# A change to a kernel

A Trainium2 kernel in raw Bass. Each change is traced through the code before it is run; then its result is given, and at the end why.

## The inputs

From the reference program:

~~~python
kernel_name = 'mk_conv_preact_d4_conv_nhwc768_r4_c496a2'
~~~

The reference program's inputs, by name, type and shape:

~~~text
x: float32 [16, 14, 14, 192]
L0_conv_Wx: float32 [576, 192]
L0_conv_bx: float32 [576]
L0_conv_Wh: float32 [576, 192]
L0_conv_bh: float32 [576]
L0_conv_Wp: float32 [192, 192]
L1_conv_qkv_w: float32 [192, 576]
L1_conv_qkv_b: float32 [576]
L1_conv_proj_w: float32 [192, 192]
L1_conv_proj_b: float32 [192]
L1_conv_rel_pos_h: float32 [31, 16]
L1_conv_rel_pos_w: float32 [31, 16]
L2_conv_gate_w: float32 [8, 192]
L2_conv_fc1_w: float32 [8, 512, 192]
L2_conv_fc1_b: float32 [8, 512]
L2_conv_fc2_w: float32 [8, 192, 512]
L2_conv_fc2_b: float32 [8, 192]
L2_conv_w1_w: float32 [512, 192]
L2_conv_w1_b: float32 [512]
L2_conv_w3_w: float32 [512, 192]
L2_conv_w3_b: float32 [512]
L2_conv_w2_w: float32 [192, 512]
L2_conv_w2_b: float32 [192]
L3_conv_qkv_w: float32 [576, 192]
L3_conv_qkv_b: float32 [576]
L3_conv_proj_w: float32 [192, 192]
L3_conv_proj_b: float32 [192]
L3_conv_rel_pos_h: float32 [27, 16]
L3_conv_rel_pos_w: float32 [27, 16]
~~~

## The kernel

This version passes the check below. Parts that the changes do not touch are left out, as marked.

~~~python
import numpy as np
import concourse.bass as bass
from concourse import mybir
from contextlib import ExitStack
f32, f32r = mybir.dt.float32, mybir.dt.float32r
bf16, fp16 = mybir.dt.bfloat16, mybir.dt.float16
ALU = mybir.AluOpType
ACT = mybir.ActivationFunctionType
AXIS = mybir.AxisListType
B, H, W, C = 16, 14, 14, 192
T = H * W
N = B * T
CP, CB = 96, 2
HEADS, HD = 12, 16
PAIRS = HEADS // 2
# ... lines 16 to 18 left out
TB = 2 * T
NT = N // TB
TH = T // 2
# ... lines 22 to 35 left out
    def sb(self, name, shape, dt=f32):
        return self.stack.enter_context(self.nc.sbuf_tensor(f"{self.tag}_{name}", shape, dt))
    def ps(self, name, banks=1):
        return self.stack.enter_context(self.nc.psum_tensor(f"{self.tag}_{name}", [128, banks, 512], f32))
    def sem(self, name):
        self.sems.append(self.nc.alloc_semaphore(f"{self.tag}_{name}"))
        return self.sems[-1]
class GroupNorm:
    CHUNK = 4
    def __init__(self, s, x, xh, xl, place=None, in_psum=None, moments=None, taken=None, avg=None, loads=True):
# ... lines 46 to 93 left out
    def load_x(self, sp, x_dram, chunks=None):
# ... lines 95 to 155 left out
        cols = slice(b * T, (b + 1) * T)
# ... lines 157 to 186 left out
    def scalar(self, act, var_sums, between=None):
# ... lines 188 to 194 left out
        for b in range(B):
            if self.moments is not None and b % self.CHUNK == 0:
                act.wait_ge(self.x_chunk[b // self.CHUNK], 16 * CB)
            for k in range(CB):
                cols = slice(b * T, (b + 1) * T)
                act.activation(self.xh[:CP, k, cols], self.x(k, cols), ACT.Identity, scale=self.rstd[:, k, b:b + 1],
                               bias=self.shift[:, k, b:b + 1]).then_inc(self.xh_ready, 1)
# ... lines 202 to 207 left out
    def tile(self, dve, x, n, added):
        dve.wait_ge(added, 2 * n + 2)
        for b in (2 * n, 2 * n + 1):
            for k, width in enumerate(self.widths):
                dve.bn_stats(self.stats[:width, k, b, :], x(k, slice(b * T, (b + 1) * T))).then_inc(self.chan, 1)
        dve.wait_ge(self.chan, 4 * n + 4)
        for b in (2 * n, 2 * n + 1):
            for k, width in enumerate(self.widths):
                dve.bn_aggr(self.moments[:width, k, b, :], self.stats[:width, k, b, :]).then_inc(self.ready, 1)
# ... lines 217 to 223 left out
        last = pe.matmul(out, w(k), x(k), start=start and n == 0, stop=stop and n == len(terms) - 1)
    return last
def gru_inputs(nc, x_in, group_avg, x_sb, xh, xl, wx_dram, gates_in, cand_in, ahead):
    ROWS_X = CP + 2
    with Scope(nc, "gi") as s:
# ... lines 229 to 232 left out
        ps = s.ps("ps", 4)
# ... lines 234 to 244 left out
        with nc.Block() as block:
# ... lines 246 to 262 left out
            def _(pe):
# ... lines 264 to 266 left out
                for n in range(NT):
                    norm.await_images(pe, 2 * n + 2)
                    cols = slice(n * TB, (n + 1) * TB)
                    for j in range(6):
# ... lines 271 to 277 left out
                        for k in range(CB):
                            rows = CP if k else ROWS_X
# ... lines 280 to 289 left out
                def tile(n):
                    for j in range(4):
                        g = n * 4 + j
                        act.wait_ge(summed, n * 6 + j + 1)
                        act.activation(part(n, j, 0), view(ps[:, (n * 6 + j) % 4, :TB]), ACT.Copy, scale=HSCALE).then_inc(p0, 1)
                        if g >= 1:
                            middle(g - 1)
# ... lines 297 to 304 left out
                def tile(n):
                    for j in range(4):
                        g = n * 4 + j
                        dve.wait_ge(p0, g + 1)
                        if g >= 3:
                            dve.wait_ge(p2, g - 2)
                        dve.scalar_tensor_tensor(view(rest[:, g % 3, :]), view(ps[:, (n * 6 + j) % 4, :TB]), HSCALE, part(n, j, 0),
                                                 ALU.mult, ALU.subtract).then_inc(r1, 1)
                    for j in range(4, 6):
                        dve.wait_ge(summed, n * 6 + j + 1)
                        dve.tensor_copy(cand_in[:, :, j - 4, 2 * n:2 * n + 2], view(ps[:, (n * 6 + j) % 4, :TB])).then_inc(cand_ready, 1)
# ... lines 316 to 318 left out
def gru(nc, gates_in, cand_in, state, w, bhn, ident32, wo_dram, wo, ahead):
    with Scope(nc, "gru") as s:
# ... lines 321 to 330 left out
        reset, keep, rn, cand, tn, kept = (s.sb(n, [128, 2, 2 * B]) for n in names)
# ... lines 332 to 337 left out
        wo_in, wo_padded, wo_high, wo_low = (s.sem(n) for n in ("wo_in", "wo_padded", "wo_high", "wo_low"))
# ... lines 339 to 349 left out
        with nc.Block() as block:
# ... lines 351 to 465 left out
            def _(pool):
# ... lines 467 to 471 left out
                for t in range(T):
# ... lines 473 to 478 left out
                    pool.tensor_tensor(hp[:, 1 - b, KEPT_LOW, :], kept[:, b, :], hp[:, 1 - b, KEPT_HIGH, :], ALU.subtract).then_inc(kept_low, 1)
# ... lines 480 to 492 left out
def gru_out(nc, state, wo, x_sb, x_dram, stored, moments, w_raw, w_parts, xh):
    PARTS = 3
    with Scope(nc, "go") as s:
# ... lines 496 to 498 left out
        ps = s.ps("ps", 4)
        high, low, summed, added = (s.sem(n) for n in ("high", "low", "summed", "added"))
# ... lines 501 to 506 left out
        with nc.Block() as block:
            @block.sync
            def _(sp):
                for n in range(NT):
                    sp.wait_ge(added, 2 * n + 2)
# ... lines 512 to 524 left out
            def _(pe):
                for n in range(NT):
                    pe.wait_ge(low, n + 1)
                    for m in range(CB):
                        i = 2 * n + m
                        if i >= 4:
                            pe.wait_ge(added, i - 3)
# ... lines 532 to 534 left out
            def _(pool):
                for n in range(NT):
# ... lines 537 to 539 left out
                    pool.tensor_tensor(part(sl, n), whole(n), part(sh, n).bitcast(f32), ALU.subtract).then_inc(low, 1)
                pool.wait_ge(w_high, 2)
                pool.tensor_tensor(wl[:, :, :, :], w_raw[0][:, :, :, :], wh[:, :, :, :].bitcast(f32), ALU.subtract).then_inc(w_low, 1)
                pool.tensor_tensor(wvl[:, :, :], w_raw[1][:, :, :], wvh[:, :, :].bitcast(f32), ALU.subtract).then_inc(w_low, 1)
            @block.vector
            def _(dve):
# ... lines 546 to 548 left out
                for n in range(NT):
                    for m in range(CB):
# ... lines 551 to 553 left out
                        dve.scalar_tensor_tensor(x, ps[:CP, i % 4, :TB], 1.0 / HSCALE, x, ALU.mult, ALU.add).then_inc(added, 1)
# ... lines 555 to 557 left out
def gru_layer(nc, ins, x_in, y_out, x_sb, x_stored, moments, ahead):
    with Scope(nc, "l0") as s:
# ... lines 560 to 568 left out
        with Scope(nc, "l0s") as s2:
            state = s2.sb("state", [128, T + 1, 2, B])
            wo = [s2.sb(n, [128, 2, CB, CP], f32r) for n in ("wo_high", "wo_low")]
# ... lines 572 to 580 left out
CHUNKS = ((0, 128), (128, 64))
# ... lines 582 to 595 left out
QUADS = HEADS // 4
ROWS = 106
Q_ROWS, REL_ROWS = 2, 50
AT_REL = 4 * N
AT_W = AT_REL + 2 * 28 * 56
AT_WO = AT_W + 2 * (QUADS * CB * 128 + CB * C)
AT_Q = AT_WO + 2 * QUADS * C
AT_K, AT_V = AT_Q + 2 * N, AT_Q + 4 * N
AT_AVG = AT_V + 1728
AT_AVERAGES = AT_REL
VW = HD + 1
AT_QKA = AT_V + 2 * B * HEADS * VW
AT_QKB = AT_QKA + 2 * N
AT_VS = AT_QKB + 2 * N
ATTENTION = AT_VS + T + TH
class Ahead:
# ... lines 612 to 617 left out
    def weights(self):
        at, parts = AT_W, []
        for dims in ((QUADS, CB, 128), (CB, C)):
            for part in range(2):
                parts.append(self.place(at, *dims, dt=f32r))
                at += int(np.prod(dims))
# ... lines 624 to 633 stand in the diff
    EIGHT = B // 2 * T // 2
    PARTS = 4
    EACH = B // PARTS
    with Scope(nc, tag) as s:
        arena = Arena(nc, s, f"{tag}_arena", ATTENTION)
        padded = ahead.get("xh") if ahead else None
        xh, xl = arena.place(0, CB, N, dt=f32r) if padded is None else padded, arena.place(2 * N, CB, N, dt=f32r)
        p32 = arena.place(0, 4, 2, TB)
        rel_tiles = arena.place(2 * N, N, dt=f32r)
        o_stage = [arena.place(at + half * (N // 2), N // 2) for at in (N, 3 * N, AT_QKB) for half in range(2)]
        o_full = [arena.place(at, N) for at in (2 * N, AT_QKB + N)]
        x_raw, q = arena.place(AT_Q, CB, N) if x_here is None else x_here, arena.place(AT_Q, 2, N, dt=f32r)
        rel_h0, rel_w0 = arena.place(AT_Q, N, dt=f32r), arena.place(AT_Q + N, N, dt=f32r)
        k = arena.place(AT_K, 2, N, dt=f32r)
        v = arena.place(AT_V, 2 * B, HEADS, VW)
        qk_a, qk_b = arena.place(AT_QKA, 2, N, dt=f32r), arena.place(AT_QKB, 2, N, dt=f32r)
        w_raw, at = [], AT_QKB
# ... lines 651 to 653 left out
        xy = arena.place(AT_QKA, CB, N)
        spread = arena.place(AT_W, 2, EIGHT)
        wo = arena.place(AT_WO, 2, CB, CP)
        rh, rl = arena.place(AT_REL, 28, 56, dt=f32r), arena.place(AT_REL + 28 * 56, 28, 56, dt=f32r)
        at = AT_W
# ... lines 659 to 664 left out
        w_split[:len(w_ahead)] = w_ahead
        wh, wl, wvh, wvl = w_split
        const, small = arena.place(AT_VS, T + TH), s.sb("small", [128, CB + 1])
# ... lines 668 to 674 stand in the diff
                         avg=ahead["avg"] if ahead else None, loads=x_here is None)
        mean_sums, var_sums, source_sums = ps[:CP, 0, :CB * B], ps[:CP, 1, :CB * B], ps[:, 2, :2 * B]
        if kept is not None:
            tile_stats = arena.place(AT_V, CB, B, 6)
            new_moments = Moments(s, kept, tile_stats, (CP, CP))
        ident_ready, q_padded, pad_ready, row_ready = s.sem("ident_ready"), s.sem("q_padded"), s.sem("pad_ready"), s.sem("row_ready")
        wo_in, filled, weights_in, rel_in, const_in, x_in_again = s.sem("pick_in"), s.sem("filled"), s.sem("weights_in"), s.sem("rel_in"), s.sem("const_in"), s.sem("x_in_again")
# ... lines 682 to 687 left out
        quarter_in = [s.sem(f"quarter{n}_in") for n in range(PARTS)]
        s_summed, mx_ready, mh_ready, ml_ready = (s.sem(n) for n in "s_summed mx_ready mh_ready ml_ready".split())
        x_ready, x_copied, t_summed, p_ready = (s.sem(n) for n in "x_ready x_copied t_summed p_ready".split())
# ... lines 691 to 697 stand in the diff
        def rel_tile(r):
            quad, j = divmod(r, REL)
            return (rel_h0, rel_w0)[j // 7] if quad == 0 else rel_tiles
# ... lines 701 to 705 left out
        def rel_bank(r):
            return REL0_BANK + r % 2 if r < REL else R_BANK
        def rel_sums(r):
            return ps[:56, rel_bank(r), :448].rearrange("p (u b w) -> p u b w", u=2, b=B)
        rel_of_step = {2 * B * quad + at: REL * (quad + 1) + j for quad in range(QUADS - 1) for j, at in enumerate(REL_STEPS)}
# ... lines 711 to 715 left out
        def last_order(item, value):
            for n in range(2 * NT - 3):
                item(NT + 3 + n)
# ... lines 719 to 724 stand in the diff
                if ahead is None or x_here is not None:
                    sp.dma_start(const[:, :], ins["attention_const"]).then_inc(const_in, 16)
                def load_weights():
# ... lines 728 to 731 left out
                if ahead is not None:
                    if x_here is None:
# ... lines 734 to 736 left out
                    if x_here is None:
                        norm.load_x(sp, x_in, (2, 3))
                elif given is None:
# ... lines 740 to 747 left out
                sp.dma_start(wo[:, :, :, :], ins[tag + "_wo"]).then_inc(wo_in, 16)
                def store_qk(quad, half, terms=range(5)):
                    sp.wait_ge(item_low, NT * quad + 4 * half + 4)
                    cols = slice(half * N // 2, (half + 1) * N // 2)
                    for n in terms:
                        rows, term, part = ((slice(0, 128), 0, 0), (slice(0, 64), 1, 1), (slice(64, 128), 1, 0),
                                            (slice(0, 64), 2, 0), (slice(64, 128), 2, 1))[n]
                        sp.dma_start(qk_dram[quad, rows, term, cols].bitcast(f32), qk_of(quad)[rows, part, cols].bitcast(f32)).then_inc(qk_stored[quad], 16)
# ... lines 756 to 760 left out
                def load(p, part, piece):
                    quad, at = divmod(p, 2)
                    cols = slice(part * EACH * T, (part + 1) * EACH * T)
                    if piece == 0:
                        if p == 0:
                            sp.wait_ge(filled, 2)
                        else:
                            sp.wait_ge(t_summed, B * (p - 1) + EACH * (part + 1))
# ... lines 769 to 775 left out
                    dst, row, src = ((q, Q_ROWS, qk[0]), (k, Q_ROWS, qk[1]), (q, REL_ROWS, rel), (q, 0, k[ROWS:ROWS + 2]))[piece]
                    rows = 2 if piece == 3 else src.shape[0]
                    sp.dma_start(dst[row:row + rows, :, cols].bitcast(f32), src[:, :, cols].bitcast(f32)).then_inc(quarter_in[part], 16)
                def eighth(h):
                    return o_stage[h // 2][:, h % 2 * EIGHT:(h % 2 + 1) * EIGHT]
                def store_sums(h):
                    sp.wait_ge(o_kept, 4 * h + 4)
                    sp.dma_start(sums_dram[h].rearrange("(j n) -> j n", j=4), o_stage[h // 2][HD:128:32, h % 2 * EIGHT:(h % 2 + 1) * EIGHT]).then_inc(sums_stored, 16)
                def load_sums(h):
# ... lines 785 to 788 left out
                def store_reciprocals(h):
                    sp.wait_ge(rec_ready, h + 1)
                    sp.dma_start(rec_dram[h].rearrange("(c n) -> c n", n=32), sums[:, :]).then_inc(rec_stored, 16)
                def load_spread(h):
                    sp.wait_ge(rec_stored, 16 * (h + 1))
                    if h < 2:
                        sp.wait_ge(spread_zero, 1)
                    else:
                        sp.wait_ge(divided, h - 1)
                    for j in range(4):
                        row = rec_dram[h].rearrange("(j n) -> j n", j=4)[j:j + 1, :].to_broadcast([HD, EIGHT])
                        sp.dma_start(spread[32 * j:32 * j + HD, h % 2, :], row).then_inc(spread_in[h % 2], 16)
                def pack(h):
                    p, half = divmod(h, 2)
                    if h == 0:
                        sp.wait_ge(rel_stored, 64 * QUADS)
                    sp.wait_ge(divided, h + 1)
# ... lines 806 to 813 stand in the diff
                    if i < IMAGES and p + 1 < PAIRS and part >= 0:
                        load(p + 1, part, piece)
                    if i < IMAGES and p > 0 and part < 0:
                        load(p, (b + B - EACH - 1) // LOADS, (b + B - EACH - 1) % LOADS)
                    if i % 5 == 3 and i < 50:
                        store_qk(2, i // 25, [i // 5 % 5])
# ... lines 820 to 838 stand in the diff
                store_rel(0, 0)
                store_rel(0, 1)
                if x_stored is not None:
                    sp.wait_ge(x_stored, 16 * NT)
                for part in range(PARTS):
                    for piece in range(LOADS):
                        load(0, part, piece)
                for half in range(2):
# ... lines 847 to 863 stand in the diff
                    sp.wait_ge(extra_in, 16 * len(extra))
            @block.gpsimd
            def _(pool):
                if padded is None:
# ... lines 868 to 872 left out
                for head in range(2):
                    pool.tensor_copy(k[:, head, :].rearrange("p (b t) -> p b t", b=B),
# ... lines 875 to 881 left out
                pool.memset(v[:TH, :, :, HD:], 1.0).then_inc(ones_ready, 1)
                pool.wait_ge(item_summed, QUADS * NT)
                pool.memset(spread[:, :, :], 0.0).then_inc(spread_zero, 1)
                for h in range(2 * PAIRS):
                    o = o_stage[h // 2][:, h % 2 * EIGHT:(h % 2 + 1) * EIGHT]
                    pool.wait_ge(spread_in[h % 2], 64 * (h // 2 + 1))
                    pool.wait_ge(o_kept, 4 * h + 4)
                    pool.wait_ge(sums_stored, 16 * (h + 1))
                    pool.tensor_tensor(o, o, spread[:, h % 2, :], ALU.mult).then_inc(divided, 1)
            @block.tensor
            def _(pe):
                def item(c):
                    quad, n = divmod(c, NT)
                    cols = slice(n * TB, (n + 1) * TB)
# ... lines 896 to 904 left out
                def value(i):
                    if i >= 2:
                        pe.wait_ge(v_ready, i - 1)
                    tok = slice(i * TH, (i + 1) * TH)
# ... lines 909 to 929 left out
                        last = pe.matmul(out, rh[:, n, :], line(low), start=False, stop=True)
                    last.then_inc(rel_summed, 1)
                def logits_by_query(g):
# ... lines 933 to 945 stand in the diff
                    pe.wait_ge(ml_ready, g + 1)
# ... lines 947 to 964 stand in the diff
                    p, c = divmod(n, B // 2)
                    if n == 0:
                        pe.wait_ge(ones_ready, 1)
                        pe.wait_ge(o_cleared, 1)
                    pe.wait_ge(p_ready, 2 * n + 2)
                    if n >= 1:
                        pe.wait_ge(o_kept, n)
                    for keys in range(2):
                        for j in range(4):
                            e, head = divmod(j, 2)
                            out = ps[32 * j:32 * j + VW, O_BANK, :T]
                            values = v[:TH, 2 * (2 * c + e) + keys, 2 * p + head, :]
                            last = pe.matmul(out, values, p32[:TH, (2 * n + e) % 4, head, keys * T:keys * T + T], start=keys == 0, stop=keys == 1)
                    last.then_inc(o_summed, 1)
                if given is None:
# ... lines 980 to 985 left out
                if padded is None:
# ... lines 987 to 997 left out
                pe.wait_ge(v_ready, 2 * B)
                pe.wait_ge(rel_low, REL)
                pe.wait_ge(ident_ready, 1)
# ... lines 1001 to 1025 stand in the diff
                    quad, n = divmod(c, NT)
                    if c == NT:
                        norm.await_images(act, B)
                        act.wait_ge(rl_ready, 1)
# ... lines 1030 to 1036 left out
                def value(i):
                    act.wait_ge(v_summed, i + 1)
                    act.activation(v[:TH, i, :, :HD], ps[:TH, V_BANK + i % 2, :C].rearrange("p (h d) -> p h d", h=HEADS), ACT.Copy).then_inc(v_ready, 1)
                def rel(r):
                    if r == 0:
                        norm.await_images(act, B)
                        if x_stored is not None:
# ... lines 1044 to 1053 left out
                def constants():
                    act.wait_ge(const_in, 16)
                    act.activation(ones_at[:TH, :], ident[:TH, :], ACT.Copy).then_inc(ident_ready, 1)
                if ahead is None:
                    constants()
                norm.scalar(act, var_sums, lambda n: first_items(n - 1) if n >= 1 else None)
                first_items(NT - 1)
                if ahead is not None:
# ... lines 1062 to 1079 stand in the diff
            def _(dve):
                def item(c):
                    quad, n = divmod(c, NT)
                    if c == 0 and w_ahead:
# ... lines 1084 to 1086 left out
                    cols = slice(n * TB, (n + 1) * TB)
                    dve.scalar_tensor_tensor(tile[:, 1, cols], ps[:, c % 4, :TB], signs[:, 0:1], tile[:, 0, cols].bitcast(f32),
                                             ALU.mult, ALU.subtract).then_inc(item_low, 1)
                def rel(r):
                    dve.wait_ge(rel_high, r + 1)
                    dve.tensor_tensor(rel_out(r, 64), rel_sums(r), rel_out(r, 0).bitcast(f32), ALU.subtract).then_inc(rel_low, 1)
                def keep_products(n):
                    p, c = divmod(n, B // 2)
                    dve.wait_ge(o_summed, n + 1)
                    if n == 2 * B:
                        dve.wait_ge(qk_stored[1], 160)
                    dve.tensor_copy(o_stage[p][:, c * T:(c + 1) * T], ps[:, O_BANK, :T]).then_inc(o_kept, 1)
                def reciprocals(h):
                    dve.wait_ge(sums_in, 16 * (h + 1))
                    dve.reciprocal(sums[:, :], sums[:, :]).then_inc(rec_ready, 1)
                if given is None:
# ... lines 1103 to 1113 left out
                first_order(rel, item)
                last_order(item, lambda i: None)
                dve.wait_ge(v_ready, 2 * B)
                dve.memset(ps[:, O_BANK, :], 0.0).then_inc(o_cleared, 1)
# ... lines 1118 to 1150 stand in the diff
def route(nc, ins, x_dram, arena, rows_dram, logits, ident, packed, w13, w2s, wh, wl, w2h, w2l, moments, averages, choices):
    CHUNK, SLOTS = 4, 4
    XA, XB, LA, LB = range(4)
    x = arena.place(0, 2, N)
    xn = arena.place(2 * N, 2, 2, T)
    rows = arena.place(2 * N + 4 * T, SLOTS, 2, 128)
    with Scope(nc, "ro") as s:
# ... lines 1158 to 1163 left out
        ps = s.ps("ps", 4)
# ... lines 1165 to 1177 left out
        def image(b):
            return b // 2, slice(b % 2 * T, b % 2 * T + T)
        def part(b, a):
            n, cols = image(b)
            return packed(n, a)[:, cols]
        with nc.Block() as block:
            @block.sync
            def _(sp):
# ... lines 1186 to 1194 left out
                for i in range(HALVES):
# ... lines 1196 to 1199 left out
                    sp.dma_start(rows_dram[i * TH:(i + 1) * TH].rearrange("t (k c) -> t k c", k=2),
                                 rows[:TH, i % SLOTS, :, :]).then_inc(stored[i % SLOTS], 16)
# ... lines 1202 to 1208 left out
            def _(pool):
                def weight_low(n):
                    if n == 0:
                        pool.wait_ge(high_ready, 1)
                        pool.tensor_tensor(wl[:, :, :], w13[:, :, 0], wh[:, :, 0, :].bitcast(f32), ALU.subtract).then_inc(low_ready, 1)
                    if n == 1:
                        pool.wait_ge(high_ready, 2)
                        pool.tensor_tensor(w2l[:, :, :], w2s[:, :, :], w2h[:, :, :].bitcast(f32), ALU.subtract).then_inc(low_ready, 1)
                    if n == 2:
                        pool.tensor_tensor(wh[64:128, :, 1, :], w13[64:128, :, 1], wh[64:128, :, 1, :].bitcast(f32), ALU.subtract).then_inc(low_ready, 1)
                    pool.wait_ge(low_ready, n + 1)
                for b in range(B):
                    pool.wait_ge(xh_ready, 2 * b + 2)
                    pool.wait_ge(xn_ready, 2 * b + 1)
                    pool.tensor_tensor(part(b, LB)[:64], xn[:64, 1, b % 2, :], part(b, XB)[:64].bitcast(f32),
                                       ALU.subtract).then_inc(lb_ready, 1)
# ... lines 1225 to 1257 left out
            def _(act):
# ... lines 1259 to 1261 left out
                act.activation(std[:, :, :].rearrange("p k b -> p (k b)"), var_sums, ACT.Sqrt, bias=eps[:, :]).then_inc(std_ready, 1)
                act.wait_ge(shift_ready, 1)
                for b in range(B + 2):
# ... lines 1265 to 1269 left out
                    if b < B:
                        if b % CHUNK == 0:
                            act.wait_ge(x_in[b // CHUNK], 48)
                        for k, a in ((1, XB), (0, XA)):
                            act.activation(part(b, a), x[:, k, b * T:(b + 1) * T], ACT.Identity, scale=rstd[:, k, b:b + 1],
                                           bias=shift[:, k, b:b + 1]).then_inc(xh_ready, 1)
# ... lines 1276 to 1284 left out
            def _(dve):
# ... lines 1286 to 1289 left out
                dve.tensor_tensor(dev[:, :, :], moments[:CP, :, :, 0], mean_s[:, :, :], ALU.subtract).then_inc(dev_ready, 1)
# ... lines 1291 to 1293 left out
                dve.tensor_tensor(spread[:, :, :], spread[:, :, :], moments[:CP, :, :, 1], ALU.add).then_inc(spread_ready, 1)
# ... lines 1295 to 1344 left out
def mixture(nc, ins, x_dram, y_dram, arena, rows_dram, picked_dram, logits, ident, packed, wh, wl, w2h, w2l, moments, ahead, choices):
    GATHERS, OUTS, LAG = 6, 4, 5
# ... lines 1347 to 1354 left out
    at = AT_SHARED
# ... lines 1356 to 1369 left out
    with Scope(nc, "mx") as s:
        new_moments = Moments(s, moments, s.sb("tile_stats", [128, 2, B, 6]), (128, 64))
# ... lines 1372 to 1385 left out
        over_steps, before = s.sb("over_steps", [128, E, 25]), s.sb("before", [128, E, E])
# ... lines 1387 to 1390 left out
        at = 0
# ... lines 1392 to 1396 left out
        ps = s.ps("ps", 8)
# ... lines 1398 to 1417 left out
        scaled, mixed, y_turned, added, done = (s.sem(n) for n in "scaled mixed y_turned added done".split())
        def down_of(t):
            return ((m, slice(at, at + width), width) for m, (at, width) in enumerate(CHUNKS))
        with nc.Block() as block:
# ... lines 1422 to 1525 left out
            def _(pe):
# ... lines 1527 to 1550 left out
                for t in range(NT):
                    for f in range(FB):
                        i = 4 * t + f
                        rows = slice(f * 128, (f + 1) * 128)
# ... lines 1555 to 1722 left out
            def _(dve):
# ... lines 1724 to 1819 left out
                def finish(t):
                    dve.wait_ge(xt_in[t % 3], 32 * (t // 3 + 1))
                    for m, cols, width in down_of(t):
                        dve.wait_ge(down_summed, 2 * t + m + 1)
                        x = yx[:width, t % 3, m, :]
                        dve.scalar_tensor_tensor(x, ps_d[:width, m, :TB], b2[:width, m:m + 1], x, ALU.add, ALU.add).then_inc(y_ready, 1)
                for i in range(4 * NT + 1):
                    if i < 4 * NT:
# ... lines 1828 to 1832 left out
                        dve.scalar_tensor_tensor(h32[:, i % 2, :], ps_3[:, i % 2, :TB], b13[:, 1, i % 4:i % 4 + 1], gate[:, i % 2, :],
                                                 ALU.add, ALU.mult).then_inc(h32_ready, 1)
                    if i >= 1:
# ... lines 1836 to 1838 left out
                        dve.tensor_tensor(hl[:, t % 2, f, :], h32[:, j % 2, :], hh[:, t % 2, f, :].bitcast(f32),
                                          ALU.subtract).then_inc(hl_ready, 1)
# ... lines 1841 to 1857 left out
                def low(b):
# ... lines 1859 to 1861 left out
                    dve.tensor_tensor(bl[:, b % 2, :128], ps_x[:, b % 2, :128], bh[:, b % 2, :128].bitcast(f32), ALU.subtract).then_inc(bl_ready, 1)
                    dve.tensor_tensor(bl[:64, b % 2, 128:], ps_x[:64, b % 2, 128:], bh[:64, b % 2, 128:].bitcast(f32), ALU.subtract).then_inc(bl_ready, 1)
                low(0)
                for n in range(BLOCKS + 2):
                    if n + 1 < BLOCKS:
                        low(n + 1)
                    if 1 <= n <= BLOCKS:
# ... lines 1869 to 1872 left out
                        dve.tensor_tensor(hgl[:, b % 2, :], ps_h[:, b % 2, :], hgh[:, b % 2, :].bitcast(f32), ALU.subtract).then_inc(hgl_ready, 1)
                    if n >= 2:
# ... lines 1875 to 1879 left out
                        dve.tensor_tensor(yg[:, b % OUTS, :], ps_y[:, b % 2, C:], yl[:, b % 2, :], ALU.add).then_inc(yg_ready, 1)
                dve.wait_ge(xs_in, 32 * NT)
                for n in range(NT):
                    for j in range(GROUP):
# ... lines 1884 to 1886 left out
                        dve.scalar_tensor_tensor(y, y2[:TH, n % 3, j, :], w2[:TH, i:i + 1], y, ALU.mult, ALU.add).then_inc(mixed, 1)
                    if n >= 1:
                        c = n - 1
                        dve.wait_ge(biased, c + 1)
                        for k, (at, width) in enumerate(CHUNKS):
                            x = xs[:width, k, c * TB:(c + 1) * TB]
                            dve.tensor_tensor(x, x, ps[:width, 2 * (c % 2) + k, :TB], ALU.add).then_inc(added, 1)
                    if n >= 2:
                        new_moments.tile(dve, lambda k, cols: xs[:CHUNKS[k][1], k, cols], n - 2, added)
                c = NT - 1
                dve.wait_ge(biased, c + 1)
                for k, (at, width) in enumerate(CHUNKS):
                    x = xs[:width, k, c * TB:(c + 1) * TB]
                    dve.tensor_tensor(x, x, ps[:width, 2 * (c % 2) + k, :TB], ALU.add).then_inc(added, 1)
                for n in (NT - 2, NT - 1):
                    new_moments.tile(dve, lambda k, cols: xs[:CHUNKS[k][1], k, cols], n, added)
def experts_layer(nc, ins, x_in, y_out, scratch, moments, ahead, averages):
    with Scope(nc, "l2") as s:
# ... lines 1905 to 1908 left out
        packed = packed_tile(arena)
# ... lines 1910 to 1913 left out
def build(nc, ins, out):
# ... lines 1915 to 1919 left out
    with Scope(nc, "to") as s:
# ... lines 1921 to 1926 left out
        attention_layer(nc, "l1", ins, scratch["x1"], halves(scratch["x2"]), scratch["qk"], scratch["rel"], scratch["sums"], scratch["rec"],
                        kept=moments, extra=((averages[0], ins["group_avg"]), (averages[1], ins["avg_out128"])), taken=moments[:CP], ahead=ahead, x_here=x_sb, x_stored=x_stored)
# ... lines 1929 to 1932 left out
def selectors():
# ... lines 1934 to 1938 left out
    sel[REL_ROWS:ROWS] = np.stack([h, w, h, w], 1).reshape(4 * H, T)
# ... lines 1940 to 1942 left out
def lay_out_attention(tag, wqkv, bqkv, wo, bo, rel_h, rel_w):
    o = {}
    wqk = np.zeros((128, QUADS, CB, 128), np.float32)
    rows = wqkv[:, :2 * C].reshape(CB, CP, 2, QUADS, 4, HD)
    wqk[:CP] = rows.transpose(1, 3, 0, 2, 4, 5).reshape(CP, QUADS, CB, 128)
    wqk[CP, :, 0] = bqkv[:2 * C].reshape(2, QUADS, 4, HD).transpose(1, 0, 2, 3).reshape(QUADS, 128)
    o["_wqk"] = wqk
    wv = np.zeros((128, CB, C), np.float32)
    wv[:CP] = wqkv[:, 2 * C:].reshape(CB, CP, C).transpose(1, 0, 2)
    wv[CP, 0] = bqkv[2 * C:]
    o["_wv"] = wv
    r = np.zeros((2, 4, HD, H + W, 4, H), np.float32)
    for n in range(H):
        for a, table in ((0, rel_h), (H, rel_w)):
            for head in range(4):
# ... lines 1958 to 1964 stand in the diff
    o["_small"][:, CB] = np.repeat(np.array([1.0, HD ** -0.5], np.float32), 64)
    return {tag + k: v for k, v in o.items()}
def channels(a):
    a = np.asarray(a)
    return np.ascontiguousarray(np.moveaxis(a.reshape(*a.shape[:-1], CB, CP), (-1, -2), (0, 1)))
def twice(a):
    return np.stack([a[..., :128], np.concatenate([a[..., 128:], a[..., 128:]], -1)], -2)
def lay_out_experts(a):
# ... lines 1973 to 1987 left out
    w2 = a["L2_conv_fc2_w"].reshape(E, C, FB, 128).transpose(0, 3, 2, 1).reshape(E, 128, FB * C)
# ... lines 1989 to 1991 left out
    row = np.arange(128)[:, None]
    shared = [np.arange(128), np.arange(BLOCKS), None, (np.arange(E)[None] < np.arange(E)[:, None]).ravel(),
              np.arange(25) * LANES, np.arange(2 * HALVES) + 1, None, None]
    shared[2] = 2 * N + TH + row + LANES * np.arange(BLOCKS)[None]
    shared[6] = row
# ... lines 1997 to 2028 left out
def kernel(**inputs):
# ... lines 2030 to 2033 left out
    ins = {k[3:-5]: nc.dram_tensor(k, v.shape, mybir.dt.from_np(v.dtype), kind="ExternalInput").ap() for k, v in arrays.items()}
# ... lines 2035 to 2038 left out
~~~

## The check

Each version is built for the chip and then run in the instruction-level simulator with its race detector on. The run must end, and the outputs must be finite and agree with the reference within bounds. A version can fail by a data race, a semaphore race, a deadlock, NaN or inf, wrong values, a read of memory that it has not written, or a refusal by the build. The simulator fills memory that was never written with NaN and refuses most reads of bytes that still belong to an earlier tile.

## Change 1, to the kernel above

~~~diff
--- before.py
+++ after.py
@@ -624,10 +624,10 @@
         return parts
 def attention_layer(nc, tag, ins, x_in, y_out, qk_dram, rel_dram, sums_dram, rec_dram, given=None, kept=None, extra=(), taken=None, ahead=None, x_here=None, x_stored=None):
     IMAGES = PAIRS * B
-    LAG = 3
+    LAG = 5
     REL = 14
     REL_STEPS = (1, 2, 3, 4, 5, 6, 7, 11, 12, 13, 14, 15, 16, 17)
-    S_BANK, R_BANK, T_BANK, O_BANK = 0, 2, 3, 7
+    S_BANKS, R_BANK, T_BANK, O_BANK = (0, 3), 2, 5, 7
     REL0_BANK, V_BANK = 4, 6
     EARLY_V = 16
     LOADS = 4
@@ -668,7 +668,7 @@
         sel, ident = const[:, :T], const[:, T:]
         bias, signs = small[:CP, :CB], small[:, CB:]
         sums = s.sb("sums", [TH, 32])
-        mt, ones_at = s.sb("mt", [128, 4, 2], bf16), s.sb("ones_at", [128, TH], bf16)
+        mt, ones_at = s.sb("mt", [128, 2, 4, 2], bf16), s.sb("ones_at", [128, TH], bf16)
         ps = s.ps("ps", 8)
         norm = GroupNorm(s, lambda block, cols: x_raw[:CP, block, cols], xh, xl,
                          place=v[:, EARLY_V:, :, :].rearrange("p i h c -> p (i h c)"), in_psum=ps[:, REL0_BANK:REL0_BANK + 2, :], moments=given, taken=taken,
@@ -691,7 +691,8 @@
         o_cleared, o_summed, o_kept = s.sem("o_cleared"), s.sem("o_summed"), s.sem("o_kept")
         extra_in = s.sem("extra_in")
         sums_stored, sums_in, rec_ready, rec_stored = (s.sem(n) for n in "sums_stored sums_in rec_ready rec_stored".split())
-        spread_zero, spread_in, divided, packed = s.sem("spread_zero"), [s.sem("spread0_in"), s.sem("spread1_in")], s.sem("divided"), [s.sem("packed0"), s.sem("packed1")]
+        spread_zero, spread_in, divided = s.sem("spread_zero"), [s.sem("spread0_in"), s.sem("spread1_in")], s.sem("divided")
+        packed = [[s.sem(f"packed_rows{block}_half{half}") for half in range(2)] for block in range(2)]
         y_summed, added, stored = (s.sem(n) for n in "y_summed added stored".split())
         def qk_of(quad):
             return (qk_a, qk_b, qk_a)[quad]
@@ -719,6 +720,10 @@
                 if n < 8:
                     for i in range(EARLY_V + 2 * n, EARLY_V + 2 * n + 2):
                         value(i)
+        def y_bank(n, m):
+            return 2 * (n % 4) + m
+        def projected_at(n, m):
+            return 4 * (n // 2) + 2 * m + n % 2
         with nc.Block() as block:
             @block.sync
             def _(sp):
@@ -806,8 +811,13 @@
                     for j in range(4):
                         e, head = divmod(j, 2)
                         row = 32 * (p % 4) + HD * head
-                        place = o_full[p // 4][row:row + HD, half * N // 2:(half + 1) * N // 2].rearrange("r (c e t) -> r c e t", c=4, e=2)[:, :, e, :]
-                        sp.dma_start(place, eighth(h)[32 * j:32 * j + HD, :].rearrange("r (c t) -> r c t", c=4)).then_inc(packed[half], 16)
+                        to = o_full[p // 4][:, half * N // 2:(half + 1) * N // 2].rearrange("r (c o e t) -> r c o e t", c=2, o=2, e=2)[:, :, :, e, :]
+                        of = eighth(h)[32 * j:32 * j + HD, :].rearrange("r (c o t) -> r c o t", c=2, o=2)
+                        if p < 4:
+                            sp.dma_start(to[row:row + HD], of).then_inc(packed[0][half], 16)
+                        else:
+                            for odd in range(2):
+                                sp.dma_start(to[64 * odd + row:64 * odd + row + HD, :, odd, :], of[:, :, odd, :]).then_inc(packed[1][half], 16)
                 def main_step(i):
                     p, b = divmod(i, B)
                     part, piece = divmod(b - EACH - 1, LOADS)
@@ -820,19 +830,19 @@
                     if i - 1 in rel_of_step and rel_of_step[i - 1] % 7 == 6:
                         quad, j = divmod(rel_of_step[i - 1], REL)
                         store_rel(quad, j // 7)
-                    n = (i - 2 * B - REL_STEPS[-1] - 2) // 4
-                    if i == 2 * B + REL_STEPS[-1] + 2 + 4 * n and 0 <= n < NT:
+                    n = (i - 5 * B) // 2
+                    if i == 5 * B + 2 * n and 0 <= n < NT:
                         if n == 0:
                             sp.wait_ge(rel_summed, QUADS * REL)
                             sp.wait_ge(qk_stored[2], 160)
                         cols = slice(n * TB, (n + 1) * TB)
                         sp.dma_start(xy[:CP, :, cols], x_in[:, :, cols]).then_inc(x_in_again, 16)
-                    for at, act_on in ((11, store_sums), (13, load_sums), (17, store_reciprocals), (19, load_spread)):
+                    for at, act_on in ((13, store_sums), (15, load_sums), (18, store_reciprocals), (20, load_spread)):
                         if i >= at and (i - at) % 8 == 0 and (i - at) // 8 < 2 * PAIRS - 1:
                             act_on((i - at) // 8)
                     if i >= 54:
                         for h in range(2 * PAIRS - 1):
-                            if i == max(8 * h + 23, 54 + 2 * h):
+                            if i == max(8 * h + 24, 54 + 2 * h) and h < 2 * PAIRS - 2:
                                 pack(h)
                 for half in range(2):
                     store_qk(0, half)
@@ -847,17 +857,17 @@
                     store_qk(1, half)
                 for i in range(IMAGES + LAG + 1):
                     main_step(i)
-                pack(2 * PAIRS - 2)
                 last = 2 * PAIRS - 1
                 store_sums(last)
                 load_sums(last)
+                pack(last - 1)
                 store_reciprocals(last)
                 load_spread(last)
                 pack(last)
                 for place, source in extra:
                     sp.dma_start(place, source).then_inc(extra_in, 16)
                 for m in range(NT):
-                    sp.wait_ge(added, 2 * m + 2)
+                    sp.wait_ge(added, 4 * (m // 2) + 4)
                     sp.dma_start(y_out[:, :, m * TB:(m + 1) * TB], xy[:CP, :, m * TB:(m + 1) * TB]).then_inc(stored, 16)
                 sp.wait_ge(stored, 16 * NT)
                 if extra:
@@ -933,13 +943,13 @@
                     p, b = divmod(g, B)
                     if b % EACH == 0:
                         pe.wait_ge(quarter_in[b // EACH], 16 * LOADS * (p + 1))
-                    if g >= 1:
-                        pe.wait_ge(ml_ready, g)
+                    if g >= 2:
+                        pe.wait_ge(ml_ready, g - 1)
                     keys = slice(b * T, (b + 1) * T)
                     for head in range(2):
                         for half in range(2):
                             queries = slice(b * T + half * TH, b * T + (half + 1) * TH)
-                            last = pe.matmul(ps[:TH, S_BANK + head, half * T:half * T + T], q[:, head, queries], k[:, head, keys],
+                            last = pe.matmul(ps[:TH, S_BANKS[g % 2] + head, half * T:half * T + T], q[:, head, queries], k[:, head, keys],
                                              start=True, stop=True)
                     last.then_inc(s_summed, 1)
                 def maxima_to_rows(g):
@@ -947,18 +957,18 @@
                     if g >= 1:
                         pe.wait_ge(x_copied, g)
                     for n in range(4):
-                        last = pe.matmul(ps[64:66, R_BANK, n * TH:n * TH + TH], mt[:TH, n, :], ones_at[:TH, :], start=True, stop=True)
+                        last = pe.matmul(ps[64:66, R_BANK, n * TH:n * TH + TH], mt[:TH, g % 2, n, :], ones_at[:TH, :], start=True, stop=True)
                     last.then_inc(x_ready, 1)
                 def logits_by_key(g):
                     b = g % B
                     pe.wait_ge(x_copied, g + 1)
-                    if g >= 2:
-                        pe.wait_ge(p_ready, g - 1)
+                    if g >= 1:
+                        pe.wait_ge(p_ready, g)
                     queries = slice(b * T, (b + 1) * T)
                     for head in range(2):
                         for half in range(2):
                             keys = slice(b * T + half * TH, b * T + (half + 1) * TH)
-                            last = pe.matmul(ps[:TH, T_BANK + 2 * (g % 2) + head, half * T:half * T + T], k[:, head, keys],
+                            last = pe.matmul(ps[:TH, T_BANK + head, half * T:half * T + T], k[:, head, keys],
                                              q[:, head, queries], start=True, stop=True)
                     last.then_inc(t_summed, 1)
                 def weigh_values(n):
@@ -1001,25 +1011,35 @@
                 for i in range(IMAGES + LAG):
                     if i < IMAGES:
                         logits_by_query(i)
-                    if 1 <= i <= IMAGES:
-                        maxima_to_rows(i - 1)
+                    if 3 <= i <= IMAGES + 2:
+                        logits_by_key(i - 3)
                     if i in rel_of_step:
                         rel(rel_of_step[i])
                     if i >= LAG and (i - LAG) % 2 == 1:
                         weigh_values((i - LAG) // 2)
                     if 1 <= i <= IMAGES:
-                        logits_by_key(i - 1)
-                pe.wait_ge(wo_in, 16)
-                for n in range(NT):
-                    if n % (NT // 2) == 0:
-                        pe.wait_ge(packed[n // (NT // 2)], 64 * PAIRS)
-                    if n >= 2:
-                        pe.wait_ge(added, 2 * n - 2)
+                        maxima_to_rows(i - 1)
+                def project_first(n):
                     cols = slice(n * TB, (n + 1) * TB)
                     for m in range(CB):
-                        out = ps[:CP, 2 * (n % 2) + m, :TB]
-                        pe.matmul(out, wo[:, 0, m, :], o_full[0][:, cols], start=True, stop=False)
-                        pe.matmul(out, wo[:64, 1, m, :], o_full[1][:64, cols], start=False, stop=True).then_inc(y_summed, 1)
+                        if n >= NT // 2:
+                            pe.wait_ge(added, projected_at(n - NT // 2, m) + 1)
+                        elif 2 * n + m == O_BANK:
+                            pe.wait_ge(o_kept, PAIRS * B // 2)
+                        pe.matmul(ps[:CP, y_bank(n, m), :TB], wo[:, 0, m, :], o_full[0][:, cols], start=True, stop=False)
+                def project_last(n):
+                    for m in range(CB):
+                        for odd in range(2):
+                            rows, cols = slice(64 * odd, 64 * odd + 64), slice((n + odd) * TB, (n + odd + 1) * TB)
+                            pe.matmul(ps[:CP, y_bank(n + odd, m), :TB], wo[rows, 1, m, :], o_full[1][rows, cols], start=False, stop=True).then_inc(y_summed, 1)
+                pe.wait_ge(wo_in, 16)
+                for half in range(2):
+                    pe.wait_ge(packed[0][half], 64 * 4)
+                    for n in range(4 * half, 4 * half + 4):
+                        project_first(n)
+                    pe.wait_ge(packed[1][half], 128 * 2)
+                    for n in range(4 * half, 4 * half + 4, 2):
+                        project_last(n)
             @block.scalar
             def _(act):
                 def item(c):
@@ -1062,18 +1082,17 @@
                     constants()
                 first_order(rel, item)
                 last_order(item, value)
-                for i in range(IMAGES + 2):
+                for i in range(IMAGES + 3):
+                    if i >= 3:
+                        g = i - 3
+                        act.wait_ge(t_summed, g + 1)
+                        if g >= 4 and g % 2 == 0:
+                            act.wait_ge(o_summed, g // 2 - 1)
+                        act.activation(p32[:TH, g % 4, :, :], ps[:TH, T_BANK:T_BANK + 2, :TB], ACT.Exp).then_inc(p_ready, 1)
                     if 1 <= i <= IMAGES:
                         b = (i - 1) % B
                         act.wait_ge(x_ready, i)
                         act.activation(q[0:2, :, b * T:(b + 1) * T], ps[64:66, R_BANK, :TB].rearrange("p (h t) -> p h t", h=2), ACT.Copy).then_inc(x_copied, 1)
-                    if i >= 2:
-                        g = i - 2
-                        act.wait_ge(t_summed, g + 1)
-                        if g >= 4 and g % 2 == 0:
-                            act.wait_ge(o_summed, g // 2 - 1)
-                        banks = ps[:TH, T_BANK + 2 * (g % 2):T_BANK + 2 * (g % 2) + 2, :TB]
-                        act.activation(p32[:TH, g % 4, :, :], banks, ACT.Exp).then_inc(p_ready, 1)
                     if i in rel_of_step:
                         rel(rel_of_step[i])
             @block.vector
@@ -1118,33 +1137,33 @@
                 for i in range(IMAGES + LAG):
                     if i < IMAGES:
                         dve.wait_ge(s_summed, i + 1)
-                        m = ps[:TH, S_BANK, 400:404]
-                        dve.tensor_reduce(m, ps[:TH, S_BANK:S_BANK + 2, :TB].rearrange("p c (h k) -> p c h k", h=2),
+                        at = S_BANKS[i % 2]
+                        m = ps[:TH, at, 400:404]
+                        dve.tensor_reduce(m, ps[:TH, at:at + 2, :TB].rearrange("p c (h k) -> p c h k", h=2),
                                           AXIS.X, ALU.max).then_inc(mx_ready, 1)
                         dve.wait_ge(mx_ready, i + 1)
-                        if i >= 1:
-                            dve.wait_ge(x_ready, i)
-                        dve.tensor_copy(mt[:TH, :, 0], m).then_inc(mh_ready, 1)
+                        if i >= 2:
+                            dve.wait_ge(x_ready, i - 1)
+                        dve.tensor_copy(mt[:TH, i % 2, :, 0], m).then_inc(mh_ready, 1)
                         dve.wait_ge(mh_ready, i + 1)
-                        dve.tensor_tensor(mt[:TH, :, 1], m, mt[:TH, :, 0], ALU.subtract).then_inc(ml_ready, 1)
+                        dve.tensor_tensor(mt[:TH, i % 2, :, 1], m, mt[:TH, i % 2, :, 0], ALU.subtract).then_inc(ml_ready, 1)
                     if i >= LAG and (i - LAG) % 2 == 1:
                         keep_products((i - LAG) // 2)
                     if i in rel_of_step:
                         rel(rel_of_step[i])
-                    if i >= 15 and i % 8 == 7 and (i - 15) // 8 < 2 * PAIRS - 1:
-                        reciprocals((i - 15) // 8)
-                for h in range((IMAGES + LAG - 1 - 15) // 8 + 1, 2 * PAIRS):
-                    reciprocals(h)
+                    if i >= 17 and i % 8 == 1:
+                        reciprocals((i - 17) // 8)
+                reciprocals(2 * PAIRS - 1)
                 dve.wait_ge(x_in_again, 16 * NT)
-                for n in range(NT):
+                for two_tiles in range(0, NT, 2):
                     for m in range(CB):
-                        x = xy[:CP, m, n * TB:(n + 1) * TB]
-                        dve.wait_ge(y_summed, 2 * n + m + 1)
-                        dve.scalar_tensor_tensor(x, ps[:CP, 2 * (n % 2) + m, :TB], bias[:, m:m + 1], x, ALU.add, ALU.add).then_inc(added, 1)
-                    if kept is not None and n >= 1:
-                        new_moments.tile(dve, lambda k, cols: xy[:CP, k, cols], n - 1, added)
-                if kept is not None:
-                    new_moments.tile(dve, lambda k, cols: xy[:CP, k, cols], NT - 1, added)
+                        for n in (two_tiles, two_tiles + 1):
+                            x = xy[:CP, m, n * TB:(n + 1) * TB]
+                            dve.wait_ge(y_summed, projected_at(n, m) + 1)
+                            dve.scalar_tensor_tensor(x, ps[:CP, y_bank(n, m), :TB], bias[:, m:m + 1], x, ALU.add, ALU.add).then_inc(added, 1)
+                    if kept is not None and two_tiles != NT // 2 - 2:
+                        for n in {0: (0, 1), 4: (2, 3, 4, 5), 6: (6, 7)}[two_tiles]:
+                            new_moments.tile(dve, lambda k, cols: xy[:CP, k, cols], n, added)
 def packed_tile(arena):
     t = arena.place(AT_PACKED, NT, 4, TB, dt=f32r)
     return lambda n, a: t[:, n, a, :]
@@ -1958,7 +1977,7 @@
                 r[0, head, :, a + n, head, :] = table[n:n + H][::-1].T
     o["_rel"] = r.reshape(128, H + W, 4 * H)
     w = np.zeros((128, 2, CB, CP), np.float32)
-    w[:, 0], w[:64, 1] = wo[:128].reshape(128, CB, CP), wo[128:].reshape(64, CB, CP)
+    w[:, 0], w[:64, 1], w[64:, 1] = wo[:128].reshape(128, CB, CP), wo[128:].reshape(64, CB, CP), wo[128:].reshape(64, CB, CP)
     o["_wo"] = w
     o["_small"] = np.zeros((128, CB + 1), np.float32)
     o["_small"][:CP, :CB] = bo.reshape(CB, CP).T
~~~

### Trace

1. Inventory, in diff order.
 - Constants: LAG 3→5. S banks become (0,1)/(3,4) by parity, T banks 5,6, R 2, O 7.
 - `mt` gains a slot axis of 2. `packed` becomes four semaphores.
 - `y_bank` and `projected_at` are new.
 - `pack` writes rows 64.. of `o_full[1]` for odd tiles.
 - SP steps move: `xy` loads, sums, reciprocals, spread, packs. The y store waits `4*(m//2)+4`.
 - PE: the order and waits of query, key and maxima change, and the projection is split in two.
 - ACT: exp moves to lag 3, before the row copy.
 - DVE: alternating S banks and `mt` slots, reciprocal steps, and a tile-pair order in the final adds and moments.
 - Host: `w[64:,1]` is filled.

2. S banks. Does query(g) overwrite unread sums? It waits `ml_ready >= g-1`, so image g-2, the previous user of that pair, has passed its last read of `m`. For g=2, ml_ready 1 covers image 0. For g=95, ml_ready 94 covers image 93.

3. `mt` slots. DVE writes `mt[:TH, i%2]` after `x_ready >= i-1`, which means maxima_to_rows(i-2) is complete. maxima_to_rows(g) itself is preceded by `pe.wait_ge(ml_ready, g + 1)`. Two slots suffice.

4. T banks. key(g) waits x_copied g+1 and p_ready g, so exp(g-1) has left banks 5,6. Is there a cycle? At PE step i, key(i-3) needs the copy of image i-3, made at ACT step i-2. It also needs exp(i-4), made at ACT step i-1, which needs key(i-4) from PE step i-1. Everything points backwards.

5. `p32`. exp(4) waits o_summed 1, from weigh_values(0) at PE step 6, while key(4) comes at PE step 7. weigh_values(0) wants p_ready 2, from exp(1) at ACT step 4. For n=47, PE step 100 wants p_ready 96. The ring of four holds, without deadlock.

6. First use of banks 3..6. REL0 banks 4,5 and V banks 6,7 are closed by the waits for `rel_low` REL and `v_ready` 2*B. Bank 3 held item 23 (c%4), and query(1) writes it with no ml_ready wait. The old step 0 wrote banks 0,1 (items 20,21) behind the same waits plus quarter_in. Whether those imply item_low 24 depends on omitted lines of `load` and `item`; this stays open.

7. SP schedule. IMAGES is 96, so steps run 0..101. store_sums(h) at 8h+13 needs keep_products(4h+3), at DVE step 8h+12. Reciprocals(h) at 8h+17 sit between load_sums at 8h+15 and store_reciprocals at 8h+18. For h=10 the steps are 93, 95, 97, 98, 100. Packs 0..9 are in the loop (h=9 at step 96), and 10 and 11 follow it. Each of the twelve is issued once.

8. Pack counts. p<4: 4 DMAs ×16 ×4 pairs = 256 = `64*4` per half. p=4,5: 8×16×2 = 256 = `128*2`. Shapes: EIGHT = 784 = 2·2·196, and `to` with e fixed is [.,2,2,196]. Odd tiles land in rows 64..127, which is where project_last(odd) reads. wo rows 64.. are filled by the host. Operand starts 0 and 64 with 64 rows are legal, and consecutive row tiles target different banks.

9. Projection banks. Banks 0,1,3,4 are free after ml_ready 96 (waited by maxima 95). Bank 2's row copy is covered by x_copied 96 (key 95), banks 5,6 by p_ready 96, and bank 7 by `o_kept` 48. For tiles 4..7, `added >= projected_at(n-4,m)+1`: n=4 gives 1 and 3, n=5 gives 2 and 4, n=7 gives 6 and 8. PE increments y_summed in the order (0,m0),(1,m0),(0,m1),(1,m1), which matches `projected_at`. SP's y stores wait for 4 per pair, so they see both channel blocks.

10. Moments after the reordered adds. `kept=moments` is passed, so the call is live. `Moments.tile` still begins with `dve.wait_ge(added, 2 * n + 2)`. In the old order tile 0's two adds were counts 1 and 2. Now the counts are: 1 = tile 0 m0, 2 = tile 1 m0, 3 = tile 0 m1, 4 = tile 1 m1. tile(0) waits `added >= 2`, then issues bn_stats(b0,k0) and bn_stats(b0,k1). The second reads `xy[:CP,1,0:196]`, written by add 3.

11. Does anything else order add 3 before that read? The adds wait on `y_summed`, which comes from PE. PE waits on `added` concern its own queue, and DVE's later y_summed waits come only at two_tiles=2. The `chan` wait follows all four bn_stats. No DVE wait for count 3 precedes the read. The Trainium skill's VectorE page says the DRAIN does not make a same-engine read-after-write safe. It also records that one intervening DVE op removed the stale reads on hardware; here add 4 and bn_stats(b0,k0) intervene, so silicon may read good data. The detector works from ordering, and the kernel guards same-engine dependencies explicitly, as in `dve.wait_ge(mx_ready, i + 1)` and `dve.wait_ge(mh_ready, i + 1)`.

12. Later tiles. tile(1) waits 4, enough. tile(2) waits 6 but needs 7; it runs after adds 9..12, whose y_summed waits follow PE's waits up to added 8, so it is ordered. tile(4) waits 10 but needs count 11, the same pattern. tile(6) waits 14 but needs 15, again the same.

13. Other placements. `xy` loads at steps 80..94 wait rel_summed 42 and qk_stored[2]. tile_stats lies over v, and DVE has passed o_summed 48 by then. Neither fails.

14. Weighing. The attention pipeline, bank reuse and packing close. The first fault met is the bn_stats read of `xy` block 1, tile 0, behind `added >= 2` when 3 is needed, present on every schedule. Bank 3 at query(1) is an undecided second place of the same class. A data race is expected; the doubt is whether the detector takes in-order DVE distance as ordering.

Verdict before the run: it fails with a data race (chance of passing: 23 in 100).

### Result

The version failed with a data race.

~~~text
RaceCondition: Single-core race (core 0)
READ(l1_arena_22_21139) without proper synchronization with prior op WRITE(l1_arena_22_21139) which is DVE instruction #2944, but this READ is only synchronized with DVE instructions through #2943.
Prior Instruction I-26388 : DVE TensorScalarPtr wait:S[l1_y_summed]>=3 out=[dt.float32@l1_arena_22_21139_set+3136:[[6272, 96], [1, 392]]] in=[dt.float32@l1_ps_set+512:[[4096, 96], [1, 392]], dt.float32@l1_small_set+1:[[3, 96], [1, 1]], dt.float32@l1_arena_22_21139_set+3136:[[6272, 96], [1, 392]]] op0=AluOpType.add reverse0=False op1=AluOpType.add reverse1=False apply_transpose=False is_tensor_scalar_addr=False is_scalar_tensor_tensor=True is_tensor_tensor_scan=False negate_second_output=False  update:S[l1_added]++1
Current Instruction I-26393 : DVE BNStats out=[dt.float32@l1_arena_32_21149_set+96:[[192, 96], [1, 6]]] in=[dt.float32@l1_arena_22_21139_set+3136:[[6272, 96], [1, 196]]]  update:S[l1_moment_chan]++1
~~~

## Trying a fix

Step 10 found it: DVE #2944, waiting `l1_y_summed` >= 3, is add 3, the write at +3136; I-26393 is the `bn_stats` reading it, synchronized only through #2943. The repair must await the whole pair; the shared `tile` also serves tile-ordered callers, so the wait belongs here.

~~~diff
--- before.py
+++ after.py
@@ -1163,4 +1163,5 @@
                             dve.scalar_tensor_tensor(x, ps[:CP, y_bank(n, m), :TB], bias[:, m:m + 1], x, ALU.add, ALU.add).then_inc(added, 1)
                     if kept is not None and two_tiles != NT // 2 - 2:
+                        dve.wait_ge(added, 2 * two_tiles + 4)
                         for n in {0: (0, 1), 4: (2, 3, 4, 5), 6: (6, 7)}[two_tiles]:
                             new_moments.tile(dve, lambda k, cols: xy[:CP, k, cols], n, added)
~~~

The new waits ask for 4, 12 and 16, exactly the adds already issued on DVE at `two_tiles` 0, 4 and 6, so none can deadlock. They cover both channel blocks of tiles 0, 2, 4 and 6 alike. The smaller waits inside `tile` stay harmless. The remaining risk is a fault that this stop hid, in the later projection tiles or the next layer; the attention loop had already run when the message came. Chance of passing: 88 in 100.

The patched version passed the check.

The pass bears out the cause, and by the code the wait for 4 cures the race at tile 0; the patched version was not run on a chip. Strictly, tile 0 needs only count 3 and tile 6 only 15, so the repair need not await the whole pair before the first tile of the call; tiles 1 and 7 wait for 4 and 16 themselves. The wait for 16 also orders tile 6, whose own threshold is 14 where 15 is needed. The wait for 12 asks more than tiles 2 and 3 need, which is 7 and 8, and closes no open fault: tiles 3 and 5 wait for enough themselves, and tiles 2 and 4 are ordered by other waits. It takes back no part of the change. The run did not test the three waits apart.

## Why change 1 failed

The deciding rule is that queue order on VectorE does not make a read-after-write safe; it comes from the Trainium skill's VectorE page. That page also measured one intervening DVE op removing the stale reads, so a chip would likely read good data here; the measured patterns are others, and harm stays unclear. Before the change, tile 0's adds were counts 1 and 2, so the same wait covered both.

The trace in hindsight. The forecast was right, and by the real cause. Step 10 decided it and step 11 excluded every other ordering. Step 12 is wrong in part. Tile 2 needs 7 and is ordered through PE's waits up to 8, but tiles 4 and 6 need 11 and 15 and wait for 10 and 14, and PE waits for no count above 8, so they are not "the same pattern". Tile 4 still comes behind the `chan` waits of tiles 2 and 3, whose bn_stats were issued after add 12. Tile 6 follows adds 13 to 16 with no such wait between, so it has tile 0's fault, and the patched version's wait for 16 cures it. The result settles step 14's doubt: the checker does not accept intervening DVE work as order. Step 6 rested on left-out lines. The patched version passed with query(1)'s first write of bank 3 unchanged, so the check finds no race there; the printed lines do not show which wait orders it.

To carry over. When a change reorders the instructions that increment a semaphore, recount which increment each waiter now needs, including helpers outside the diff whose threshold is a formula such as `2 * n + 2`, on the same engine too.
